# A change to a kernel

A Trainium2 kernel in raw Bass. Each change is traced through the code before it is run; then its result is given, and at the end why.

## The inputs

From the reference program:

~~~python
kernel_name = 'mk_decoder_postln_d2_seqx_r8_49f7e9'
~~~

The reference program's inputs, by name, type and shape:

~~~text
x: float32 [8, 56, 256]
ctx_2048: float32 [8, 1500, 256]
mask_BxS2_ik0: int32 [8, 1500]
L0_attn_Wq: float32 [256, 2048]
L0_attn_bq: float32 [2048]
L0_attn_Wk: float32 [256, 2048]
L0_attn_bk: float32 [2048]
L0_attn_Wv: float32 [256, 2048]
L0_attn_bv: float32 [2048]
L0_attn_Wo: float32 [2048, 256]
L0_attn_bo: float32 [256]
L0_xattn_Wq: float32 [256, 256]
L0_xattn_bq: float32 [256]
L0_xattn_Wkv: float32 [256, 512]
L0_xattn_bkv: float32 [512]
L0_xattn_Wp: float32 [256, 256]
L0_xattn_bp: float32 [256]
L0_ffn_w1: float32 [256, 256]
L0_ffn_w3: float32 [256, 256]
L0_ffn_w2: float32 [256, 256]
L0_ffn_wr: float32 [8, 256]
L1_attn_Wq: float32 [256, 256]
L1_attn_bq: float32 [256]
L1_attn_Wk: float32 [256, 256]
L1_attn_bk: float32 [256]
L1_attn_Wv: float32 [256, 256]
L1_attn_bv: float32 [256]
L1_attn_Wo: float32 [256, 256]
L1_attn_bo: float32 [256]
L1_xattn_Wq: float32 [256, 256]
L1_xattn_bq: float32 [256]
L1_xattn_Wk: float32 [256, 256]
L1_xattn_bk: float32 [256]
L1_xattn_Wv: float32 [256, 256]
L1_xattn_bv: float32 [256]
L1_xattn_Wo: float32 [256, 256]
L1_xattn_bo: float32 [256]
L1_xattn_ln_gamma: float32 [256]
L1_xattn_ln_beta: float32 [256]
L1_xattn_residual_scale: float32 []
L1_ffn_gate_weight: float32 [8, 256]
L1_ffn_gate_up_weights: float32 [8, 352, 256]
L1_ffn_down_weights: float32 [8, 256, 176]
L1_ffn_shared_gate_up: float32 [704, 256]
L1_ffn_shared_down: float32 [256, 352]
~~~

## The kernel

This version passes the check below. Parts that the changes do not touch are left out, as marked.

~~~python
from contextlib import ExitStack
import numpy as np
import concourse.bass as bass
from concourse import mybir
from concourse.alu_op_type import AluOpType as ALU
F32 = mybir.dt.float32
BF16 = mybir.dt.bfloat16
F16 = mybir.dt.float16
I16 = mybir.dt.int16
I32 = mybir.dt.int32
U32 = mybir.dt.uint32
ACT = mybir.ActivationFunctionType
AX = mybir.AxisListType
B, T, D, S = 8, 56, 256, 1500
TOKENS = B * T
TP = 2 * T
TT = TOKENS // TP
C2 = D // 128
KEYS = B * S
KP = 125
KT = KEYS // KP
H = 16
HD = D // H
# ... lines 24 to 28 left out
UNIT = 2 * KP
V_STEP = 2
UNITS = KEYS // UNIT
PAIRS = H // 2
BLOCK = 500
BLOCKS = KEYS // BLOCK
# ... lines 35 to 38 left out
CHUNKS = 4
CHUNK = KEYS // CHUNKS
CHUNK_LOADS = 6
# ... lines 42 to 47 stand in the diff
class Core:
    def __init__(self, nc, ctx):
        self.nc, self.ctx = nc, ctx
        self.held, self.used = [], []
    def sem(self, name):
        self.held.append(self.nc.alloc_semaphore(name))
        return self.held[-1]
    def clear_sems(self, pool):
        for sem in self.used:
            pool.sem_clear(sem)
    def release_sems(self):
        for sem in self.used:
            self.nc.release_semaphore(sem)
# ... lines 61 to 63 left out
    def sems(self, prefix, names):
        return {n: self.sem(f"{prefix}_{n}") for n in names.split()}
def linker(engine, sem, before=0):
    done = [before]
    def link(instruction):
        done[0] += 1
        instruction.then_inc(sem, 1)
        engine.wait_ge(sem, done[0])
# ... lines 72 to 75 left out
    for _ in range(n):
# ... lines 77 to 81 left out
        last = nc.vector.bn_stats(k.stats[:, t, :], k.sum[:, t, :])
    link(last)
    for t in range(TT):
        last = nc.vector.bn_aggr(k.mv[:, t, :], k.stats[:, t, :])
# ... lines 86 to 89 left out
        last = nc.vector.tensor_scalar(k.x_tok[:, t, :], k.sum[:, t, :], k.mv[:, t, 0:1],
                                       k.rstd[:, t:t + 1], ALU.subtract, ALU.mult)
    last.then_inc(s["x_ready"], 1)
def norm_scalar(nc, act, k, s, xT_psum):
    act.wait_ge(s["var_ready"], 1)
    nc.scalar.activation(k.std[:], k.mv[:, :, 1], ACT.Sqrt, bias=EPS).then_inc(s["std_ready"], 1)
    act.wait_ge(s["xT_psum"], 1)
    nc.scalar.activation(k.x_T[:], xT_psum, ACT.Copy).then_inc(s["xT_ready"], 1)
# ... lines 98 to 110 left out
def attention_tensor(nc, pe, k, s, score_operands, value_product, sc, pt, o, spare=None):
    for g in range(GROUPS + 3):
        if g < GROUPS:
            p, heads = g // 4, range(4 * (g % 4), 4 * (g % 4) + 4)
# ... lines 115 to 141 left out
def attention_vector(nc, dve, k, s, add_term, sc):
# ... lines 143 to 147 left out
    for g in range(GROUPS + 1):
# ... lines 149 to 157 left out
        if g >= 1:
# ... lines 159 to 163 left out
            nc.vector.tensor_tensor(k.prob[:, i % 2], k.expo[:, i % 2],
                                    bcast(k.row[:, i % 2, 8:12].unsqueeze(2), [TP, 4, TP]),
                                    ALU.mult).then_inc(s["p_ready"], 1)
def attention_scalar(nc, act, k, s, pt, o, place_output):
    for g in range(GROUPS + 3):
        if g < GROUPS:
# ... lines 170 to 172 left out
            for j in range(4):
                last = nc.scalar.activation(k.expo[:, g % 2, j], k.shift[:, g % 2, j], ACT.Exp,
                                            bias=k.row[:, g % 2, j:j + 1],
# ... lines 176 to 188 left out
def attention_buffers(nc, ctx, k):
    buffer = lambda name: ctx.enter_context(nc.sbuf_tensor(f"{name}_{k.phase}", [TP, 2, 4, TP], F32))
    k.shift, k.expo, k.prob, k.probT = buffer("shift"), buffer("expo"), buffer("prob"), buffer("probT")
    k.row = ctx.enter_context(nc.sbuf_tensor(f"row_{k.phase}", [TP, 2, 12], F32))
def layer0_attention(nc, k, d):
    k.phase = "a0"
    with ExitStack() as ctx:
        sb = lambda n, sh, dt=F32: ctx.enter_context(nc.sbuf_tensor(n, sh, dt))
# ... lines 197 to 202 left out
        k_T = sb("a0_kT", [128, H, TOKENS])
# ... lines 204 to 210 left out
        ps = ctx.enter_context(nc.psum_tensor("a0_ps", [128, 8, 512], F32))
# ... lines 212 to 215 left out
        with nc.Block() as block:
            @block.sync
            def _(sp):
                sp.dma_start(k.x_T[:], d["x_T"].rearrange("(c p) n -> p c n", p=128)).then_inc(s["x"], 16)
                for i in range(4):
                    of = slice(i * 4 * DH0, (i + 1) * 4 * DH0)
# ... lines 222 to 352 left out
    at = slice(chunk * CHUNK, (chunk + 1) * CHUNK)
# ... lines 354 to 363 left out
K_SLOTS, V_SLOTS, ROW_SLOTS = 3, 2, 3
# ... lines 365 to 377 left out
    pair, at = divmod(second(T) - BLOCKS - 2, BLOCKS)
# ... lines 379 to 387 left out
        for _ in range(SIDE_EACH):
# ... lines 389 to 393 left out
    at, n = {}, 0
    for T in range(TIMES):
# ... lines 396 to 404 left out
def layer0_cross_attention(nc, k, d):
    with ExitStack() as ctx:
        sb = lambda n, sh, dt=F32: ctx.enter_context(nc.sbuf_tensor(n, sh, dt))
        SLOTS = 6
# ... lines 409 to 438 left out
        q_heads = lambda x: x.rearrange("p t (h e) -> p (t h) e", e=HD)
# ... lines 440 to 445 left out
        row = sb("c0_row", [128, 3, 7])
        row_parts = sb("c0_rowparts", [128, 2, 7, 3], F16)
        offset = sb("c0_offset", [KP, TOKENS], F16)
        total = sb("c0_total", [KP, 32])
# ... lines 450 to 452 left out
        probs = late(KP, 5376, 2688).bitcast(F16).rearrange("p (s a n) -> p s a n", s=SLOTS, a=2)
# ... lines 454 to 458 left out
        ctx_T = late(128, 0, 896).rearrange("p (c n) -> p c n", c=C2)
# ... lines 460 to 462 left out
        bias = k.sum_all[0:TP, 2 * D:3 * D]
# ... lines 464 to 466 left out
        side_k = k_back_all[:, 0:K_SLOTS * C2 * UNIT].rearrange("p (s c n) -> p s c n", s=K_SLOTS, c=C2)
        side_v = halves_all[0:KP, 0:V_SLOTS * 2 * H * (HD + 1)]\
            .rearrange("p (s t h e) -> p s t h e", s=V_SLOTS, t=2, e=HD + 1)
        ps = ctx.enter_context(nc.psum_tensor("c0_ps", [128, 8, 512], F32))
# ... lines 471 to 479 left out
        turned = ps[:, 6:8, :].bitcast(F16).rearrange("p b (i c j n) -> p b i c j n", i=2, c=C2, j=2)
# ... lines 481 to 483 left out
        k_stored, v_stored = (s["k_st0"], s["k_st1"], s["k_st2"]), (s["v_st0"], s["v_st1"])
        y = ps[0:TP, 2:4, :].rearrange("p b (t n) -> p (b t) n", n=D)
        pv = ps[:, 3, 0:TOKENS]
# ... lines 487 to 489 left out
        def rounds(engine, step, flush=lambda r: None, after={}):
# ... lines 491 to 504 left out
        def wait_unit(engine, sem, r, u, lag=0, per_unit=1):
            if isinstance(r, int) and r * IN_LOOP + u < lag:
                return
            engine.wait_ge(sem, per_unit * (r * IN_LOOP + (u - lag + 1)))
        with nc.Block() as block:
            @block.sync
            def _(sp):
                def load_unit(m):
                    before = m - ROW_SLOTS
                    if before >= SIDE_EARLY:
                        sp.wait_ge(s["given"], place["side", 4 * before + 3] + 1)
                    elif before >= 0:
                        sp.wait_ge(s["v_given"], 2 * before + 2)
# ... lines 518 to 524 left out
                def load(r, u):
                    wait_unit(sp, cs["kv"], r, u, 3)
                    sp.dma_start(rows[:, u % 3], ctx_src[:, :, bass.ds(r * (IN_LOOP * UNIT) + u * UNIT, UNIT)])\
                        .then_inc(loaded[u % 3], 16)
# ... lines 529 to 545 left out
                def load_queries():
                    sp.wait_ge(cs["q_stored"], 16)
                    for side in range(2):
                        for j, part in enumerate(Q_PARTS):
                            if part is not None:
                                at = 64 * side + 16 * j
                                sp.dma_start(qx[at:at + 16, :, :], k.q_parts[part].rearrange(
                                    "(a b p) n -> b p a n", b=2, p=HD)[side]).then_inc(s["qx"], 16)
# ... lines 554 to 583 left out
                def load_projection():
                    sp.wait_ge(cs["v_times"], KT // V_STEP)
                    sp.dma_start(w, d["c0_Wp"].rearrange("(c p) n -> p c n", p=128)).then_inc(s["w"], 16)
                    sp.dma_start(bias, d["c0_bp"].partition_broadcast(TP)).then_inc(s["w"], 16)
                for T in range(TIMES):
                    load_in_first_pass(T)
                    for part in side_halves(T):
                        if part % 2 == 0:
                            continue
                        m, kind = part // 4, part // 2 % 2
                        if part < EARLY_PARTS:
                            sp.wait_ge(s["v_taken" if kind else "k_taken"], 2 * m + 2)
# ... lines 596 to 607 stand in the diff
                        load_projection()
                    if 0 <= second(T) < PAIRS * BLOCKS:
                        pair, at = divmod(second(T), BLOCKS)
                        if at % (BLOCKS // CHUNKS) == BLOCKS // CHUNKS - 1 and pair + 2 < PAIRS:
                            sp.wait_ge(s["scored2"], pair * KT + (at + 1) * TILES_PER_BLOCK)
                            load_keys(sp, k, pair + 2, at // (BLOCKS // CHUNKS))
                for a in range(K_SLOTS):
                    sp.wait_ge(k_stored[a], UNITS // K_SLOTS * 16)
# ... lines 616 to 618 left out
            def _(pool):
                nc.gpsimd.memset(ones_row[:], 1.0 / UNSCALE).then_inc(cs["ones_row"], 1)
                nc.gpsimd.memset(fold[:], 0.0).then_inc(s["const"], 1)
                def scale_back(r, u):
                    wait_unit(pool, cs["k_float"], r, u)
                    nc.gpsimd.tensor_tensor(
                        k_back[:, u % 3].rearrange("p j (h e) -> p j h e", e=HD),
                        k_back[:, u % 3].rearrange("p j (h e) -> p j h e", e=HD),
                        bcast(k_scale[:, u % 3, :].rearrange("p (j h) -> p j h", j=2).unsqueeze(3),
                              [KP, 2, H, HD]), ALU.mult).then_inc(cs["k_back"], 1)
# ... lines 629 to 639 left out
                for i in range(4):
                    pool.wait_ge(s["const"], i + 1)
                    of = slice((i % 2) * wide, (i % 2 + 1) * wide)
# ... lines 643 to 651 left out
                def sum_values(group):
                    pool.wait_ge(cs["v_steps"], 8 * group + 8)
                    if group == 0:
                        pool.wait_ge(cs["stored"], (UNITS // 2) * 32)
                    tiles = v_steps[:, 16 * group:16 * group + 16, :].rearrange("p (j a) n -> p j a n", a=2)
# ... lines 657 to 667 left out
                for n in range(PAIRS * KT):
                    pool.wait_ge(s["exp"], n + 1)
                    nc.gpsimd.tensor_scalar(probs[:, n % SLOTS], expo[:, n % SLOTS], ROUND_AT, 1.0,
                                            ALU.add, ALU.mult).then_inc(s["rounded"], 1)
            @block.tensor
            def _(pe):
                keep_busy(nc, k, ps[:, 7, :], 15)
                pe.wait_ge(cs["ones"], 1)
                def project(r, u):
# ... lines 677 to 679 left out
                    for kv in range(2):
                        of = slice(kv * D, (kv + 1) * D)
                        bank = ps[0:KP, 2 * (u % 3) + kv, :]
# ... lines 683 to 685 left out
                        for j in range(2):
                            for c in range(C2):
                                last = nc.tensor.matmul(bank[:, j * D:(j + 1) * D],
                                                        rows[:, u % 3, c, j * KP:(j + 1) * KP],
                                                        kv_w[:, c, of], start=False, stop=(c == C2 - 1),
                                                        skip_group_check=True)
                    last.then_inc(cs["kv"], 1)
                def turn(r, u):
                    wait_unit(pe, cs["lo"], r, u)
                    wait_unit(pe, cs["placed"], r, u, 2)
                    for i in range(2):
                        for c in range(C2):
                            for j in range(2):
                                last = nc.tensor.transpose(turned[:, u % 2, i, c, j, 0:KP],
                                                           halves[:, u % 3, i, j, c * 128:(c + 1) * 128],
                                                           k.ident_h[0:KP, 0:KP])
                    last.then_inc(cs["kT"], 1)
# ... lines 703 to 733 left out
                def first(T, t, a, n):
                    pair, at = divmod(T, BLOCKS)
                    of, q0 = slice(64 * a, 64 * a + 64), 64 * a + t * 128
# ... lines 737 to 768 left out
                def side(part):
                    m, kind, half = part // 4, part // 2 % 2, part % 2
# ... lines 771 to 775 left out
                    if part < EARLY_PARTS:
                        bank, done = ps[:, 4 + 2 * kind + half, :], s["v_given" if kind else "k_given"]
# ... lines 778 to 781 left out
                    else:
                        n = place["side", part]
                        bank, done = ring(n), s["given"]
# ... lines 785 to 795 left out
                def score(n):
                    pair, tile = divmod(n, KT)
                    if tile == 0:
                        pe.wait_ge(s["taken"], place["maxima", pair] + 1)
                    if n >= 2:
                        pe.wait_ge(s["exp"], n - 1)
                    keys = slice(tile * KP, (tile + 1) * KP)
                    for a in range(2):
                        of = slice(64 * a, 64 * a + 64)
                        last = nc.tensor.matmul(ps[0:KP, 4 + 2 * (n % 2) + a, 0:TOKENS], kx[of, pair % 2, keys],
                                                qx[of, pair, :], start=True, stop=True)
                    last.then_inc(s["scored2"], 1)
                def product(b):
                    pair, at = divmod(b, KT // 2)
                    pe.wait_ge(s["rounded"], 2 * b + 2)
                    if at == 0 and pair > 0:
                        pe.wait_ge(s["pv_sb"], pair)
                    for g in range(4):
                        n = 2 * b + g // 2
                        nc.tensor.matmul(ps[32 * g:32 * g + 32, 3, 0:TOKENS], total[:],
                                         expo[:, n % SLOTS, g % 2, :], start=(at == 0), stop=False,
                                         skip_group_check=True)
                    for g in range(4):
                        n, h = 2 * b + g // 2, 2 * pair + g % 2
                        last = nc.tensor.matmul(ps[32 * g:32 * g + HD, 3, 0:TOKENS],
                                                v_steps[:, n % KT, h * HD:(h + 1) * HD],
                                                probs[:, n % SLOTS, g % 2, :], start=False, stop=True,
                                                skip_group_check=True)
                    if at % 8 == 7:
                        if b == 7:
                            pe.wait_ge(s["vlink"], 7 * (KT // 16))
                        for g in range(4):
                            h = 2 * pair + g % 2
                            last = nc.tensor.matmul(ps[32 * g:32 * g + HD, 3, 0:TOKENS],
                                                    v_sums[:, at // 8, g // 2, h * HD:(h + 1) * HD], offset[:],
                                                    start=False, stop=True, skip_group_check=True)
                    last.then_inc(s["pv"], 1)
# ... lines 833 to 1079 left out
            def _(act):
# ... lines 1081 to 1131 left out
                def take_side_keys(j):
                    m, half = j // 2, j % 2
# ... lines 1134 to 1136 left out
                    nc.scalar.activation(side_k[:, m % K_SLOTS, half, :], ps[:, 4 + half, 0:UNIT], ACT.Identity,
                                         bias=side_bk[:, half:half + 1]).then_inc(s["k_taken"], 1)
# ... lines 1139 to 1168 left out
def route_choose(nc, link, k, gates, normalise, chosen):
# ... lines 1170 to 1174 left out
        last = nc.vector.max(r[:, t, 16:24], r[:, t, 0:8])
    link(last)
    for t in range(TT):
        last = nc.vector.max_index(k.route_at[:, t, :], r[:, t, 16:24], r[:, t, 0:8])
# ... lines 1179 to 1185 left out
    for i in range(2):
        to = (r[:, :, 8:16], gates)[i]
# ... lines 1188 to 1190 left out
    nc.vector.tensor_tensor(gates, gates, r[:, :, 8:16], ALU.add).then_inc(chosen, 1)
def layer0_mlp(nc, k, d):
    with ExitStack() as ctx:
        sb = lambda n, sh, dt=F32: ctx.enter_context(nc.sbuf_tensor(n, sh, dt))
# ... lines 1195 to 1201 left out
        ps = ctx.enter_context(nc.psum_tensor("f0_ps", [128, 8, 512], F32))
        s = k.sems("f0", "wr w1 w3 w2 layer1 logits shifted exp gates h1 h1_sb h2 h2_sb mixed mixed_sb y link zero iota " + NORM_SEMS)
        logits = ps[0:TP, 0, 0:TT * E].rearrange("p (t e) -> p t e", e=E)
        h2_ps = ps[0:TP, 3:5, :].rearrange("p b (t n) -> p (b t) n", n=D)
        with nc.Block() as block:
            @block.sync
            def _(sp):
# ... lines 1209 to 1214 left out
            def _(pool):
# ... lines 1216 to 1220 left out
            def _(pe):
# ... lines 1222 to 1258 left out
            def _(act):
                act.wait_ge(s["shifted"], 1)
                nc.scalar.activation(k.route[:, :, 8:16], k.route[:, :, 0:8], ACT.Exp).then_inc(s["exp"], 1)
# ... lines 1262 to 1267 left out
            def _(dve):
# ... lines 1269 to 1274 left out
                dve.wait_ge(s["exp"], 1)
# ... lines 1276 to 1282 left out
def layer1_attention(nc, k, d):
    k.phase = "a1"
    with ExitStack() as ctx:
        sb = lambda n, sh, dt=F32: ctx.enter_context(nc.sbuf_tensor(n, sh, dt))
        w, wo, bqk, bv, bo = k.a1_weights
        q_T = sb("a1_qT", [128, C2, TOKENS])
        k_T = sb("a1_kT", [128, C2, TOKENS])
        q_heads = sb("a1_qheads", [128, C2, 8, TOKENS])
        v = sb("a1_v", [TP, TT, D])
        term = sb("a1_term", [TP, H, TP])
# ... lines 1293 to 1296 left out
        attention_buffers(nc, ctx, k)
        ps = ctx.enter_context(nc.psum_tensor("a1_ps", [128, 8, 512], F32))
        s = k.sems("a1", "qk q_sb k_sb v v_sb q_heads const mask head_mask term o_all oT oT_sb y link "
# ... lines 1300 to 1303 left out
        slopes = [(2.0 ** (-2.0 ** -(np.log2(H) - 3))) ** (i + 1) for i in range(H)]
        with nc.Block() as block:
            @block.sync
# ... lines 1307 to 1312 stand in the diff
                nc.gpsimd.iota(place_i[:].rearrange("p (b t) -> p b t", b=2), pattern=[[0, 2], [1, T]], base=0,
                               channel_multiplier=0).then_inc(s["const"], 1)
                pool.wait_ge(s["const"], 2)
                nc.gpsimd.affine_select(out=k.head_mask[:], in_=k.head_mask[:], compare_op=ALU.is_ge, fill=0.0,
                                        base=0, pattern=[[-HD, 8]], channel_multiplier=1).then_inc(s["const"], 1)
                nc.gpsimd.tensor_copy(place[:], place_i[:]).then_inc(s["mask"], 1)
                pool.wait_ge(s["const"], 3)
                nc.gpsimd.affine_select(out=k.head_mask[:], in_=k.head_mask[:], compare_op=ALU.is_ge, fill=0.0,
                                        base=HD - 1, pattern=[[HD, 8]], channel_multiplier=-1)\
                    .then_inc(s["head_mask"], 1)
                pool.wait_ge(s["mask"], 1)
                for h in range(H):
                    nc.gpsimd.tensor_scalar(term[:, h, :], place[:], float(-(T - 1)), float(np.float32(slopes[h])),
                                            ALU.add, ALU.mult).then_inc(s["const"], 1)
                pool.wait_ge(s["const"], 3 + H)
                nc.gpsimd.affine_select(out=term[:], in_=term[:], compare_op=ALU.is_ge, fill=MASKED, base=0,
                                        pattern=[[0, H], [-1, TP]], channel_multiplier=1).then_inc(s["const"], 1)
                pool.wait_ge(s["const"], 4 + H)
                nc.gpsimd.affine_select(out=term[:, :, 0:T], in_=term[:, :, 0:T], compare_op=ALU.is_ge,
                                        fill=MASKED, base=T - 1, pattern=[[0, H], [0, T]], channel_multiplier=-1)\
# ... lines 1333 to 1335 left out
            def _(pe):
# ... lines 1337 to 1349 left out
                pe.wait_ge(s["q_heads"], C2)
# ... lines 1351 to 1370 left out
            def _(act):
                act.wait_ge(s["qk"], 1)
                for c in range(C2):
                    nc.scalar.activation(q_T[:, c, :], ps[:, c, 0:TOKENS], ACT.Identity,
                                         bias=bqk[:, 0, c:c + 1]).then_inc(s["q_sb"], 1)
                act.wait_ge(s["q_sb"], C2)
                act.wait_ge(s["head_mask"], 1)
                mask_heads(nc, k, q_heads, q_T).then_inc(s["q_heads"], 1)
# ... lines 1379 to 1384 left out
                nc.scalar.activation(o_T[:], ps[:, 0:2, 0:TOKENS], ACT.Copy).then_inc(s["oT_sb"], 1)
                norm_scalar(nc, act, k, s, ps[:, 2:4, 0:TOKENS])
            @block.vector
            def _(dve):
# ... lines 1389 to 1391 left out
                for c in range(C2):
                    nc.vector.tensor_scalar(k_T[:, c, :], ps[:, 2 + c, 0:TOKENS], bqk[:, 1, c:c + 1], None,
                                            ALU.add).then_inc(s["k_sb"], 1)
# ... lines 1395 to 1397 left out
                dve.wait_ge(s["q_sb"], C2)
                dve.wait_ge(s["head_mask"], 1)
                nc.vector.tensor_tensor(q_heads[:, 0], bcast(q_T[:, 0:1, :], [128, 8, TOKENS]),
                                        bcast(k.head_mask[:].unsqueeze(2), [128, 8, TOKENS]), ALU.mult)\
                    .then_inc(s["q_heads"], 1)
                dve.wait_ge(s["term"], 1)
                def add_term(g, out, scores):
                    h = 4 * (g % 4)
                    return nc.vector.scalar_tensor_tensor(
                        out, scores[0:TP, 0:4 * TP].rearrange("p (j t) -> p j t", j=4), 1.0 / np.sqrt(HD),
                        term[:, h:h + 4, :], ALU.mult, ALU.add)
# ... lines 1409 to 1411 left out
def mask_heads(nc, k, q_heads, q_T):
    for h in range(8):
        last = nc.scalar.activation(q_heads[:, 1, h, :], q_T[:, 1, :], ACT.Copy, scale=k.head_mask[:, h:h + 1])
    return last
def layer1_cross_attention(nc, k, d):
# ... lines 1417 to 1474 stand in the diff
                    for c in range(C2):
                        last = nc.tensor.matmul(ps[:, 2 + o, 0:TOKENS], w[:, 0, c, o * 128:(o + 1) * 128],
                                                k.x_T[:, c, :], start=(c == 0), stop=(c == C2 - 1))
# ... lines 1478 to 1530 stand in the diff
                        last = nc.tensor.matmul(y[:, t, :], ctx_T[:, c, t * TP:(t + 1) * TP], w[:, 1, c, :],
                                                start=(c == 0), stop=(c == C2 - 1))
                last.then_inc(s["y"], 1)
                norm_tensor(nc, pe, k, s, ps[:, 2:4, 0:TOKENS], ps[:, 5, :], 60)
            @block.scalar
            def _(act):
                act.wait_ge(s["q"], 1)
                act.wait_ge(s["rs"], 1)
                for c in range(C2):
                    nc.scalar.activation(q_T[:, c, :], ps[:, 2 + c, 0:TOKENS], ACT.Identity, scale=0.25,
# ... lines 1541 to 1605 stand in the diff
                def link(ins):
                    n[0] += 1
                    ins.then_inc(s["link"], 1)
                    dve.wait_ge(s["link"], n[0])
                row = lambda name: bcast(rows_of[name][0:TP, :].unsqueeze(1), [TP, TT, D])
                link(nc.vector.tensor_tensor(delta[:], y, row("bo"), ALU.add))
                link(nc.vector.tensor_scalar(delta[:], delta[:], rs[:, 0:1], None, ALU.mult))
# ... lines 1613 to 1620 left out
                for t in range(TT):
                    last = nc.vector.tensor_scalar(delta[:, t, :], delta[:, t, :], k.mv[:, t, 0:1],
                                                   k.rstd[:, t:t + 1], ALU.subtract, ALU.mult)
                link(last)
                link(nc.vector.tensor_tensor(delta[:], delta[:], row("gamma"), ALU.mult))
                link(nc.vector.tensor_tensor(delta[:], delta[:], row("beta"), ALU.add))
                link(nc.vector.tensor_copy(k.res[:], k.x_tok[:]))
                norm_vector(nc, dve, link, k, s, delta[:])
EC = E * F // 128
SC = -(-FS // 128)
def size(n):
    return min(128, FS - (n - EC) * 128) if n >= EC else 128
def attention_weights(nc, cross, own, k):
    sb = lambda ctx, n, sh, dt=F32: ctx.enter_context(nc.sbuf_tensor(n, sh, dt))
# ... lines 1635 to 1641 stand in the diff
    w, wo, bqk, bv, bo = k.a1_weights
    for i in range(3):
        sp.dma_start(w[:, i], d["a1_Wqkv"][i].rearrange("(c p) n -> p c n", p=128)).then_inc(loaded, 16)
# ... lines 1645 to 1651 left out
    sp.dma_start(bqk[:], d["c1_bqk"]).then_inc(loaded, 16)
    for n in rows_of:
        sp.dma_start(rows_of[n][:], d[f"c1_{n}"].partition_broadcast(KP)).then_inc(loaded, 16)
# ... lines 1655 to 1670 stand in the diff
                 sb("f1_wd", [128, EC + SC, D]))
def load_expert(sp, k, d, loaded, i):
    wr, wgu, sgu, wd = k.experts
    if i < 2:
        sp.dma_start(wgu[:, i], d["f1_Wgu"][i].rearrange("(c p) n -> p c n", p=128)).then_inc(loaded, 16)
    elif i < 4:
        sp.dma_start(sgu[:, i - 2], d["f1_Sgu"][i - 2].rearrange("(c p) n -> p c n", p=128)).then_inc(loaded, 16)
    elif i == 4:
        sp.dma_start(wr[:], d["f1_wr"].rearrange("(c p) n -> p c n", p=128)).then_inc(loaded, 16)
    elif i == 5:
        sp.dma_start(wd[:, 0:EC, :], d["f1_Wd"].rearrange("(c p) n -> p c n", p=128)).then_inc(loaded, 16)
    else:
        n = EC + i - 6
        at = (n - EC) * 128
        sp.dma_start(wd[0:size(n), n, :], d["f1_Sd"][at:at + size(n), :]).then_inc(loaded, 16)
EXPERT_LOADS = 6 + SC
def layer1_experts(nc, k, d):
    with ExitStack() as ctx:
        sb = lambda n, sh, dt=F32: ctx.enter_context(nc.sbuf_tensor(n, sh, dt))
# ... lines 1690 to 1696 left out
        ps = ctx.enter_context(nc.psum_tensor("f1_ps", [128, 8, 512], F32))
        s = k.sems("f1", "logits shifted exp gates gT gT_sb sel select up silu mid inner down link "
# ... lines 1699 to 1701 left out
        with nc.Block() as block:
            @block.sync
            def _(sp):
# ... lines 1705 to 1708 left out
            def _(pool):
# ... lines 1710 to 1717 left out
            def _(pe):
# ... lines 1719 to 1724 left out
                def up(n):
# ... lines 1726 to 1729 left out
                    of = sgu if n >= EC else wgu
# ... lines 1731 to 1748 left out
                def down(n):
                    pe.wait_ge(s["inner"], n + 1)
                    for t in range(TT):
                        last = nc.tensor.matmul(y[:, t, :], inner[0:size(n), n % 2, t * TP:(t + 1) * TP],
                                                wd[0:size(n), n, :], start=(n == 0 and t % 2 == 0), stop=True,
                                                skip_group_check=True)
# ... lines 1755 to 1761 left out
            def _(act):
                act.wait_ge(s["shifted"], 1)
                nc.scalar.activation(k.route[:, :, 8:16], k.route[:, :, 0:8], ACT.Exp).then_inc(s["exp"], 1)
                act.wait_ge(s["gT"], 1)
                nc.scalar.activation(gates_T[:], ps[0:E, 5, 0:TOKENS], ACT.Copy).then_inc(s["gT_sb"], 1)
# ... lines 1767 to 1773 left out
                nc.scalar.activation(k.std[:], k.mv[:, :, 1], ACT.Sqrt, bias=EPS).then_inc(s["std_ready"], 1)
            @block.vector
            def _(dve):
# ... lines 1777 to 1780 left out
                dve.wait_ge(s["exp"], 1)
                route_choose(nc, link, k, gates[:], False, s["gates"])
                for n in range(EC + SC):
# ... lines 1784 to 1789 left out
                    to = mid[0:r, :] if n < EC else inner[0:r, n % 2, :]
# ... lines 1791 to 1798 left out
def program(nc, k, d, phases=99):
    ctx = k.ctx
    sb = lambda n, sh, dt=F32: ctx.enter_context(nc.sbuf_tensor(n, sh, dt))
# ... lines 1802 to 1815 left out
    k.ident = sb("ident", [128, 128])
# ... lines 1817 to 1820 left out
    k.expert_i = sb("expert_i", [TP, E], I32)
    k.expert = sb("expert", [TP, E])
# ... lines 1823 to 1830 stand in the diff
        for n, sublayer in enumerate(sublayers[:phases]):
            if n in (1, 3):
                k.retire_sems()
            if n in (2, 4):
# ... lines 1835 to 1840 stand in the diff
                k.kx_floats = k.kx[:, 1, :].bitcast(F32)
# ... lines 1842 to 1851 stand in the diff
         for n, v in arrays.items()}
    d["out"] = nc.dram_tensor("out", (TOKENS, D), F32, kind="ExternalOutput").ap()
    with ExitStack() as ctx:
        program(nc, Core(nc, ctx), d, phases)
def layout(inputs):
# ... lines 1857 to 1860 left out
    out = {
        "x": x, "x_T": x.T, "ctx_T": a["ctx_2048"].reshape(KEYS, D).T,
        "mask": a["mask_BxS2_ik0"].reshape(KT, KP).T,
# ... lines 1864 to 1893 left out
~~~

## The check

Each version is built for the chip and then run in the instruction-level simulator with its race detector on. The run must end, and the outputs must be finite and agree with the reference within bounds. A version can fail by a data race, a semaphore race, a deadlock, NaN or inf, wrong values, a read of memory that it has not written, or a refusal by the build. The simulator fills memory that was never written with NaN and refuses most reads of bytes that still belong to an earlier tile.

## Change 1, to the kernel above

~~~diff
--- before.py
+++ after.py
@@ -42,6 +42,9 @@
 SPLIT_SCALE = 16.0
 UNSCALE = 1.0 / (SPLIT_SCALE * SPLIT_SCALE)
 ROUND_AT = 1024.0
+HALF = S // 2
+HALF_TILES = HALF // KP
+HALF_UNITS = HALF // UNIT
 K_PARTS = (0, 1, None, 0)
 Q_PARTS = (0, 0, None, 1)
 MAX_ROW = 32
@@ -596,12 +599,14 @@
                         else:
                             sp.wait_ge(s["taken"], place["side", part] + 1)
                         if kind == 0:
-                            sp.dma_start(k.k1_T.rearrange("(c p) n -> p c n", p=128)[:, :, m * UNIT:(m + 1) * UNIT],
-                                         side_k[:, m % K_SLOTS]).then_inc(k_stored[m % K_SLOTS], 16)
+                            at = m % HALF_UNITS * UNIT
+                            sp.dma_start(k.k1_T[m // HALF_UNITS][:, :, at:at + UNIT], side_k[:, m % K_SLOTS])\
+                                .then_inc(k_stored[m % K_SLOTS], 16)
                         else:
                             if m + ROW_SLOTS < UNITS:
                                 load_unit(m + ROW_SLOTS)
-                            sp.dma_start(k.v1.rearrange("(t p) n -> p t n", p=KP)[:, 2 * m:2 * m + 2, :],
+                            at = m % HALF_UNITS * 2
+                            sp.dma_start(k.v1[m // HALF_UNITS][:, at:at + 2, :],
                                          side_v[:, m % V_SLOTS].rearrange("p t h e -> p t (h e)"))\
                                 .then_inc(v_stored[m % V_SLOTS], 16)
                     if T == 2 * BLOCKS:
@@ -1307,6 +1312,8 @@
             def _(sp):
                 for n in range(4):
                     load_half(sp, k, n)
+                for i in range(EXPERT_LOADS):
+                    load_expert(sp, k, d, k.experts_loaded, i)
             @block.gpsimd
             def _(pool):
                 nc.gpsimd.memset(k.head_mask[:], 1.0).then_inc(s["const"], 1)
@@ -1417,58 +1424,40 @@
     with ExitStack() as ctx:
         sb = lambda n, sh, dt=F32: ctx.enter_context(nc.sbuf_tensor(n, sh, dt))
         TILES = S // KP
+        BUFFERS, CLIPPED, PROBS = 3, 3, 4
+        TWOS = KT // 2
         w, bqk, rows_of, rs, mask_i = k.c1_weights
         q_T = sb("c1_qT", [128, C2, TOKENS])
         q_heads = sb("c1_qheads", [128, C2, 8, TOKENS])
         k_T, v = k.c1_kv
-        clipped = sb("c1_clipped", [KP, 2, H * T])
-        probs = sb("c1_probs", [KP, 3, H * T])
+        clipped = sb("c1_clipped", [KP, CLIPPED, H * T])
+        probs = sb("c1_probs", [KP, PROBS, H * T])
         attend = sb("c1_attend", [KP, 2, KT])
         acc_sb = sb("c1_acc", [128, 4 * T])
         sums = sb("c1_sums", [T, 4, H])
-        out = sb("c1_out", [T, 2, D])
+        out = sb("c1_out", [T, D])
         ctx_T = sb("c1_ctxT", [128, C2, TOKENS])
         delta = sb("c1_delta", [TP, TT, D])
         ps = ctx.enter_context(nc.psum_tensor("c1_ps", [128, 8, 512], F32))
-        s = k.sems("c1", "experts q q_sb q_heads zero attend scored "
+        s = k.sems("c1", "q q_sb q_heads zero attend scored "
                    "clip exp pv link acc_sb turned rows merged ctx_out y rs var2 std2 " + NORM_SEMS)
         y = ps[0:TP, 0:2, :].rearrange("p b (t n) -> p (b t) n", n=D)
-        def sequences(engine, tile, later=(), at_end=()):
-            def sequence(b, parity):
-                for i in range(TILES):
-                    tile(b, parity, i)
-                    for after, work in later:
-                        if i == after and b > 0:
-                            work(b - 1, 1 - parity)
-            for b in range(B):
-                sequence(b, b % 2)
-            for work in at_end:
-                work()
-            for _, work in later:
-                work(B - 1, 1)
+        acc = ps[:, 6, 0:4 * T]
+        turned = ps[0:T, 7, :].rearrange("p (h e) -> p h e", e=32)
         def since(engine, sem, n, lag):
-            if isinstance(n, int) and n < lag:
-                return
-            engine.wait_ge(sem, n + (1 - lag))
-        def before(n):
-            return n // TILES, n // TILES % 2, n % TILES
+            if n >= lag:
+                engine.wait_ge(sem, n + (1 - lag))
         def column(h):
-            return 8 * (h % 8 // 4) + 4 * (h // 8) + h % 4
-        def acc(parity):
-            return ps[:, 6 + parity, 0:4 * T]
-        def turned(parity):
-            return ps[0:T, parity, :].rearrange("p (h e) -> p h e", e=32)
+            return 8 * (h // 2 % 2) + 4 * (h % 8 // 4) + 2 * (h // 8) + h % 2
+        def bank(n, half):
+            return ps[0:KP, 2 * (n % BUFFERS) + half, :]
         with nc.Block() as block:
             @block.sync
             def _(sp):
-                def load(n):
+                for n in range(4, 2 * B):
                     sp.wait_ge(s["pv"], (n - 3) * HALF_TILES)
                     load_half(sp, k, n)
-                for n in range(4, 2 * B):
-                    load(n)
-                    if n - 4 < EXPERT_LOADS:
-                        load_expert(sp, k, d, s["experts"], n - 4)
-                sp.wait_ge(s["experts"], 16 * EXPERT_LOADS)
+                sp.wait_ge(k.experts_loaded, 16 * EXPERT_LOADS)
             @block.tensor
             def _(pe):
                 for o in range(C2):
@@ -1478,53 +1467,71 @@
                 last.then_inc(s["q"], 1)
                 keep_busy(nc, k, ps[:, 5, :], 24)
                 pe.wait_ge(s["zero"], 1)
-                def product(b, parity, i):
-                    n = b * TILES + i
-                    since(pe, s["exp"], n, 0)
-                    if i == 0:
-                        since(pe, s["acc_sb"], b, 2)
-                    for n in range(4):
+                pe.wait_ge(s["q_heads"], C2)
+                def score(n, group, c):
+                    b, i = divmod(n, TILES)
+                    half, at = divmod(i, HALF_TILES)
+                    of, heads = slice(32 * group, 32 * group + 32), slice(2 * group, 2 * group + 2)
+                    to = 2 * T * (2 * (group // 2) + c)
+                    return nc.tensor.matmul(
+                        bank(n, group % 2)[:, to:to + 2 * T].rearrange("p (h t) -> p h t", h=2),
+                        k_T[of, b % 2, half, c, at * KP:(at + 1) * KP],
+                        q_heads[of, c, heads, b * T:(b + 1) * T], start=True, stop=True)
+                def score_two(m):
+                    n = 2 * m
+                    b, i = divmod(n, TILES)
+                    if i % HALF_TILES == 0:
+                        pe.wait_ge(k.half_loaded[2 * (b % 2) + i // HALF_TILES], 32 * (b // 2 + 1))
+                    since(pe, s["clip"], n + 1, BUFFERS)
+                    for swapped in range(2):
+                        for c in range(C2):
+                            score(n + swapped, 0, c)
+                            score(n + swapped, 1, c)
+                            score(n + 1 - swapped, 2, c)
+                            last = score(n + 1 - swapped, 3, c)
+                    last.then_inc(s["scored"], 2)
+                def product(n):
+                    b, i = divmod(n, TILES)
+                    pe.wait_ge(s["exp"], n + 1)
+                    if i == 0 and b > 0:
+                        pe.wait_ge(s["acc_sb"], b)
+                    for a in range(4):
                         for g in range(4):
-                            h = 4 * n + g
-                            last = nc.tensor.matmul(acc(parity)[32 * g:32 * g + HD + 1, n * T:(n + 1) * T],
-                                                    v[:, parity, i, h, :],
-                                                    probs[:, i % 3, column(h) * T:(column(h) + 1) * T],
-                                                    start=(i == 0 and n == 0), stop=True, skip_group_check=True)
+                            h = 4 * a + g
+                            last = nc.tensor.matmul(acc[32 * g:32 * g + HD + 1, a * T:(a + 1) * T],
+                                                    v[:, b % 2, i, h, :],
+                                                    probs[:, n % PROBS, column(h) * T:(column(h) + 1) * T],
+                                                    start=(i == 0 and a == 0), stop=True, skip_group_check=True)
                     last.then_inc(s["pv"], 1)
-                def tile(b, parity, i):
-                    n = b * TILES + i
-                    if i % HALF_TILES == 0:
-                        pe.wait_ge(k.half_loaded[2 * parity + i // HALF_TILES], 32 * (b // 2 + 1))
-                    if n == 0:
-                        pe.wait_ge(s["q_heads"], C2)
-                    since(pe, s["clip"], n, 2)
-                    for c in range(C2):
-                        for a in range(2):
-                            of, heads = slice(64 * a, 64 * a + 64), slice(4 * a, 4 * a + 4)
-                            last = nc.tensor.matmul(
-                                ps[0:KP, 2 + 2 * (i % 2) + a, c * 4 * T:(c + 1) * 4 * T].rearrange(
-                                    "p (h t) -> p h t", h=4),
-                                k_T[of, parity, c, i * KP:(i + 1) * KP], q_heads[of, c, heads, bass.ds(b * T, T)],
-                                start=True, stop=True)
-                    last.then_inc(s["scored"], 1)
-                    if n >= 2:
-                        product(*before(n - 2))
-                def turn(b, parity):
+                def turn(b):
                     pe.wait_ge(s["acc_sb"], b + 1)
-                    since(pe, s["ctx_out"], b, 2)
-                    for n in range(4):
-                        last = nc.tensor.matmul(ps[0:T, parity, n * 128:(n + 1) * 128],
-                                                acc_sb[:, n * T:(n + 1) * T], k.ident[:], start=True, stop=True)
+                    if b >= 1:
+                        pe.wait_ge(s["ctx_out"], b)
+                    for a in range(4):
+                        last = nc.tensor.matmul(ps[0:T, 7, a * 128:(a + 1) * 128],
+                                                acc_sb[:, a * T:(a + 1) * T], k.ident[:], start=True, stop=True)
                     last.then_inc(s["turned"], 1)
-                def merge(b, parity):
+                def merge(b):
                     pe.wait_ge(s["rows"], b + 1)
                     for c in range(C2):
-                        last = nc.tensor.matmul(ps[:, parity, c * T:(c + 1) * T],
-                                                out[:, parity, c * 128:(c + 1) * 128], k.ident[0:T, 0:T],
+                        last = nc.tensor.matmul(ps[:, 7, c * T:(c + 1) * T],
+                                                out[:, c * 128:(c + 1) * 128], k.ident[0:T, 0:T],
                                                 start=True, stop=True)
                     last.then_inc(s["merged"], 1)
-                sequences(pe, tile, ((4, turn), (7, merge)), (lambda: product(*before(KT - 2)),
-                                                              lambda: product(*before(KT - 1))))
+                for m in range(TWOS):
+                    b, i = divmod(2 * m, TILES)
+                    score_two(m)
+                    if m >= 2:
+                        product(2 * m - 4)
+                        product(2 * m - 3)
+                    if i == 6 and b > 0:
+                        turn(b - 1)
+                    if i == 10 and b > 0:
+                        merge(b - 1)
+                for n in range(KT - 4, KT):
+                    product(n)
+                turn(B - 1)
+                merge(B - 1)
                 pe.wait_ge(s["ctx_out"], B)
                 for t in range(TT):
                     for c in range(C2):
@@ -1541,65 +1548,73 @@
                                          bias=bqk[:, 0, c:c + 1]).then_inc(s["q_sb"], 1)
                 act.wait_ge(s["q_sb"], C2)
                 mask_heads(nc, k, q_heads, q_T).then_inc(s["q_heads"], 1)
-                act.wait_ge(s["attend"], 2)
-                def tile(b, parity, i):
-                    n = b * TILES + i
-                    since(act, s["clip"], n, 0)
-                    since(act, s["pv"], n, 3)
-                    at = bass.ds(n, 1)
-                    nc.scalar.activation(probs[:, i % 3], clipped[:, i % 2], ACT.Exp,
-                                         scale=attend[:, 0, at], bias=attend[:, 1, at]).then_inc(s["exp"], 1)
-                def merge(b, parity):
+                def keep(b):
+                    act.wait_ge(s["pv"], b * TILES + TILES)
+                    if b >= 1:
+                        act.wait_ge(s["turned"], b)
+                    nc.scalar.activation(acc_sb[:], acc, ACT.Copy).then_inc(s["acc_sb"], 1)
+                def merge(b):
                     act.wait_ge(s["merged"], b + 1)
-                    nc.scalar.activation(ctx_T[:, :, bass.ds(b * T, T)],
-                                         ps[:, parity, 0:C2 * T].rearrange("p (c t) -> p c t", c=C2),
+                    nc.scalar.activation(ctx_T[:, :, b * T:(b + 1) * T],
+                                         ps[:, 7, 0:C2 * T].rearrange("p (c t) -> p c t", c=C2),
                                          ACT.Copy).then_inc(s["ctx_out"], 1)
-                sequences(act, tile, ((8, merge),))
+                for n in range(KT):
+                    b, i = divmod(n, TILES)
+                    act.wait_ge(s["clip"], n + 1)
+                    since(act, s["pv"], n, PROBS)
+                    nc.scalar.activation(probs[:, n % PROBS], clipped[:, n % CLIPPED], ACT.Exp)\
+                        .then_inc(s["exp"], 1)
+                    if i == 2 and b > 0:
+                        keep(b - 1)
+                    if i == 11 and b > 0:
+                        merge(b - 1)
+                keep(B - 1)
+                merge(B - 1)
                 act.wait_ge(s["var2"], 1)
                 nc.scalar.activation(k.std[:], k.mv[:, :, 1], ACT.Sqrt, bias=EPS).then_inc(s["std2"], 1)
                 norm_scalar(nc, act, k, s, ps[:, 2:4, 0:TOKENS])
             @block.vector
             def _(dve):
-                nc.vector.memset(ps[:, 6:8, :], 0.0).then_inc(s["zero"], 1)
+                nc.vector.memset(ps[:, 6, :], 0.0).then_inc(s["zero"], 1)
                 nc.vector.tensor_scalar(bqk[:, 0, :], bqk[:, 0, :], 0.25, None, ALU.mult).then_inc(s["rs"], 1)
                 nc.vector.tensor_scalar(rs[:], rs[:], 0.0, 0.3, ALU.max, ALU.min).then_inc(s["rs"], 1)
                 nc.vector.tensor_scalar(attend[:, 0, :], mask_i[:], 0.5, None, ALU.is_gt).then_inc(s["attend"], 1)
                 dve.wait_ge(s["attend"], 1)
-                nc.vector.tensor_scalar(attend[:, 1, :], attend[:, 0, :], 50.0, -50.0, ALU.mult, ALU.add)\
+                nc.vector.tensor_scalar(attend[:, 1, :], attend[:, 0, :], 100.0, -50.0, ALU.mult, ALU.add)\
                     .then_inc(s["attend"], 1)
                 dve.wait_ge(s["q_sb"], C2)
                 nc.vector.tensor_tensor(q_heads[:, 0], bcast(q_T[:, 0:1, :], [128, 8, TOKENS]),
                                         bcast(k.head_mask[:].unsqueeze(2), [128, 8, TOKENS]), ALU.mult)\
                     .then_inc(s["q_heads"], 1)
-                def tile(b, parity, i):
-                    n = b * TILES + i
-                    since(dve, s["scored"], n, 0)
-                    since(dve, s["exp"], n, 2)
-                    nc.vector.tensor_scalar(clipped[:, i % 2].rearrange("p (c n) -> p c n", c=C2),
-                                            ps[0:KP, 2 + 2 * (i % 2):4 + 2 * (i % 2), 0:TOKENS], -50.0, 50.0,
-                                            ALU.max, ALU.min).then_inc(s["clip"], 1)
-                def keep(b, parity):
-                    dve.wait_ge(s["pv"], b * TILES + TILES)
-                    since(dve, s["turned"], b, 1)
-                    nc.vector.tensor_copy(acc_sb[:], acc(parity)).then_inc(s["acc_sb"], 1)
-                def normalise(b, parity):
+                dve.wait_ge(s["attend"], 2)
+                def normalise(b):
                     dve.wait_ge(s["turned"], b + 1)
                     n = [0]
                     def link(ins):
                         n[0] += 1
                         ins.then_inc(s["link"], 1)
                         dve.wait_ge(s["link"], b * 5 + n[0])
-                    total = turned(parity)[:, :, HD]
+                    total = turned[:, :, HD]
                     link(nc.vector.reciprocal(sums[:, 0, :], total))
                     link(nc.vector.tensor_tensor(sums[:, 1, :], sums[:, 0, :], total, ALU.mult))
                     link(nc.vector.tensor_scalar(sums[:, 2, :], sums[:, 1, :], 1e-8, None, ALU.add))
                     link(nc.vector.reciprocal(sums[:, 3, :], sums[:, 2, :]))
                     link(nc.vector.tensor_tensor(sums[:, 1, :], sums[:, 0, :], sums[:, 3, :], ALU.mult))
-                    since(dve, s["merged"], b, 2)
+                    if b >= 1:
+                        dve.wait_ge(s["merged"], b)
                     nc.vector.tensor_tensor(
-                        out[:, parity].rearrange("p (h e) -> p h e", e=HD), turned(parity)[:, :, 0:HD],
+                        out[:].rearrange("p (h e) -> p h e", e=HD), turned[:, :, 0:HD],
                         bcast(sums[:, 1, :].unsqueeze(2), [T, H, HD]), ALU.mult).then_inc(s["rows"], 1)
-                sequences(dve, tile, ((2, keep), (5, normalise)))
+                for n in range(KT):
+                    b, i = divmod(n, TILES)
+                    dve.wait_ge(s["scored"], n - n % 2 + 2)
+                    since(dve, s["exp"], n, CLIPPED)
+                    nc.vector.tensor_scalar(clipped[:, n % CLIPPED].rearrange("p (a n) -> p a n", a=2),
+                                            ps[0:KP, 2 * (n % BUFFERS):2 * (n % BUFFERS) + 2, 0:TOKENS], -50.0,
+                                            attend[:, 1, n:n + 1], ALU.max, ALU.min).then_inc(s["clip"], 1)
+                    if i == 8 and b > 0:
+                        normalise(b - 1)
+                normalise(B - 1)
                 dve.wait_ge(s["y"], 1)
                 n0 = B * 5
                 n = [n0]
@@ -1635,7 +1650,7 @@
     k.c1_weights = (sb(cross, "c1_w", [128, 2, C2, D]), sb(cross, "c1_bqk", [128, 2, C2]),
                     {n: sb(cross, f"c1_{n}", [KP, D]) for n in ("bo", "gamma", "beta")},
                     sb(cross, "c1_rs", [TP, 1]), sb(cross, "c1_maski", [KP, KT], I32))
-    k.c1_kv = (sb(cross, "c1_kT", [128, 2, C2, S]), sb(cross, "c1_v", [KP, 2, S // KP, H, HD + 1]))
+    k.c1_kv = (sb(cross, "c1_kT", [128, 2, 2, C2, HALF]), sb(cross, "c1_v", [KP, 2, S // KP, H, HD + 1]))
     k.a1_weights = (sb(own, "a1_w", [128, 3, C2, D]), sb(own, "a1_wo", [128, C2, D]),
                     sb(own, "a1_bqk", [128, 2, C2]), sb(own, "a1_bv", [TP, D]), sb(own, "a1_bo", [TP, D]))
 def load_attention(sp, k, d, loaded):
@@ -1655,16 +1670,12 @@
     sp.dma_start(rs[:], d["c1_scale"].partition_broadcast(TP)).then_inc(loaded, 16)
     sp.dma_start(mask_i[:], d["mask"]).then_inc(loaded, 16)
     return 7 + 5 + len(rows_of)
-HALF = S // 2
-HALF_TILES = HALF // KP
 def load_half(sp, k, n):
     k_T, v = k.c1_kv
     parity, half = n // 2 % 2, n % 2
-    keys, tiles = slice(half * HALF, (half + 1) * HALF), slice(half * HALF_TILES, (half + 1) * HALF_TILES)
-    sp.dma_start(k_T[:, parity, :, keys], k.k1_T.rearrange("(c p) n -> p c n", p=128)[:, :, n * HALF:(n + 1) * HALF])\
-        .then_inc(k.half_loaded[n % 4], 16)
-    sp.dma_start(v[:, parity, tiles].rearrange("p t h e -> p t (h e)"), k.v1.rearrange("(t p) n -> p t n", p=KP)[
-        :, n * HALF_TILES:(n + 1) * HALF_TILES, :]).then_inc(k.half_loaded[n % 4], 16)
+    tiles = slice(half * HALF_TILES, (half + 1) * HALF_TILES)
+    sp.dma_start(k_T[:, parity, half], k.k1_T[n]).then_inc(k.half_loaded[n % 4], 16)
+    sp.dma_start(v[:, parity, tiles].rearrange("p t h e -> p t (h e)"), k.v1[n]).then_inc(k.half_loaded[n % 4], 16)
 def expert_weights(nc, ctx, k):
     sb = lambda n, sh: ctx.enter_context(nc.sbuf_tensor(n, sh, F32))
     k.experts = (sb("f1_wr", [128, C2, E]), sb("f1_wgu", [128, 2, C2, E * F]), sb("f1_sgu", [128, 2, C2, FS]),
@@ -1823,8 +1834,8 @@
     k.head_mask = sb("head_mask", [128, 8])
     k.q_parts = nc.dram_tensor("q_parts", (2, D, TOKENS), F16).ap()
     k.k_parts = nc.dram_tensor("k_parts", (2, D, KEYS), F16).ap()
-    k.k1_T = nc.dram_tensor("k1_T", (D, KEYS), F32).ap()
-    k.v1 = nc.dram_tensor("v1", (KEYS, H * (HD + 1)), F32).ap()
+    k.k1_T = nc.dram_tensor("k1_T", (2 * B, 128, C2, HALF), F32).ap()
+    k.v1 = nc.dram_tensor("v1", (2 * B, KP, HALF_TILES, H * (HD + 1)), F32).ap()
     sublayers = [layer0_attention, layer0_cross_attention, layer0_mlp,
                  layer1_attention, layer1_cross_attention, layer1_experts]
     with ExitStack() as cross, ExitStack() as own:
@@ -1835,6 +1846,7 @@
                 k.release_sems()
             if n == 3:
                 k.half_loaded = [k.sem(f"c1_half{i}") for i in range(4)]
+                k.experts_loaded = k.sem("experts")
             if n == 1:
                 k.v_scale = cross.enter_context(nc.sbuf_tensor("v_scale", [KP, D], F32))
                 k.kx = cross.enter_context(nc.sbuf_tensor("kx", [128, 2, KEYS], F16))
@@ -1842,10 +1854,10 @@
                 k.kx_loaded = [[k.sem(f"kx_loaded{slot}{c}") for c in range(CHUNKS)] for slot in range(2)]
             if n == 2:
                 cross.close()
+                expert_weights(nc, ctx, k)
                 attention_weights(nc, ctx, own, k)
             if n == 4:
                 own.close()
-                expert_weights(nc, ctx, k)
             sublayer(nc, k, d)
 def build(nc, arrays, phases=99):
     d = {n: nc.dram_tensor(f"in_{n}", v.shape, mybir.dt.from_np(v.dtype), kind="ExternalInput").ap()
~~~

### Trace

1. The diff, hunk by hunk.
- Constants: HALF = 750 and HALF_TILES = 6, moved to the top; HALF_UNITS = 750/250 = 3, added there.
- Layer 0 stores: `k.k1_T` and `k.v1` are addressed by half sequence.
- a1 sync: expert loads are issued here, on `k.experts_loaded`.
- c1 setup: `clipped` 3 slots, `probs` 4, one `out`; banks 0-5 hold scores, 6 `acc`, 7 `turned` and merge; new `column`.
- c1 tensor: `score_two` on four 32-row groups; `scored` rises by 2.
- c1 scalar: takes over `keep`; Exp without scale or bias.
- c1 vector: memset of bank 6 only; clip with a pointer upper bound.
- `c1_kT`, `load_half` and the DRAM shapes follow the half layout.
- `program`: expert buffers are allocated at n == 2, and the semaphore at n == 3.

2. DRAM layout. UNITS = 48, so `m // HALF_UNITS` runs 0..15, matching 2*B = 16. Unit 0 goes to columns 0:250 of half 0; unit 4 to 250:500 of half 1; unit 47 to 500:750 of half 15. The values use `at = m % 3 * 2`, tiles 0-1, 2-3, 4-5. Key 250m + 125t + p lands at [m//3][p, at+t], which is where tile `i` of a half is read. Shapes agree: [128, 2, 250] and [125, 2, 272] stored, [128, 2, 750] and [125, 6, 272] loaded. Reusing the name `at` is harmless, since `pair, at = divmod(...)` assigns it again before its later use.

3. Half loads. For n = 4 the wait is `pv` >= 6: products 0..5 are done, and each followed its own score, so both k_T and v of half 0 are free. For n = 15 it is 72, and half 11 held tiles 66..71. Each semaphore gets two increments of 16 per load, and the tensor engine waits for 32*(b//2+1) at i = 0 and 6. The Trainium skill says that only the full count proves a DMA landed; a full 32 is awaited before a later load can be issued on that semaphore, so partial counts cannot mix.

4. Head order. In `score`, rows 32*group hold heads 2*group and 2*group+1 of chunk c. The output is half `group % 2`, block `2*(group//2)+c`, then h % 2. For h = 13: c = 1, group 2, half 0, block 3, giving column 7. `column(13)` = 8*(6%2) + 4*(5//4) + 2*1 + 1 = 7. For h = 2: group 1, giving 8 both ways. The map agrees.

5. Score banks. `since(pe, s["clip"], n + 1, 3)` waits for clip >= n-1. At n = 2, clip >= 1 frees tile 0, whose banks tile 3 takes; tile 2 is fresh. At n = 94, clip >= 93 frees tiles 91 and 92, needed by 94 and 95. Before tile 0, banks 2 and 3 held q; `q_heads` >= 2 follows both readers through `q_sb`. Vector waits `scored` >= n - n%2 + 2, so 2 for tiles 0 and 1, and 96 for 95.

6. Do row groups collide? With swapped = 0, groups 0, 1 write tile n and groups 2, 3 write tile n+1: four different banks. With swapped = 1 they exchange. At the boundary `score(n+1, 2, 1)` is followed, one matmul later, by `score(n+1, 0, 0)` into the same bank from another row tile, with no wait. The Trainium skill gives start and end in program order for matmuls, yet also says different row tiles must not write one bank at the same time. Group 0 must first finish its own `score(n, 0, 1)`, issued just before, so an overlap could only be a few nanoseconds. The columns are disjoint, so no order of these writes changes a value; whether the simulator flags this pair of one queue is not shown. The suspicion stays open.

7. The -50/50 clip. `attend[:, 1]` becomes 50 or -50. A masked key clips to -50 and yields exp(-50), as scale 0 and bias -50 did; an attended key clips to ±50. Vector itself waits `attend` >= 2 before reading it. The operand is fp32 [KP, 1] beside an immediate and one PSUM input, which is a legal form.

8. Clipped and probs. Clip n waits exp >= n-2, so tile n-3 was read. Exp n waits pv >= n-3, so product n-4 is done. Product n waits exp n+1. Slots 3 and 4 match these lags.

9. Bank 6. The zero memset is awaited by `zero`. Product of i = 0, a = 0 carries start for each quadrant g, clearing that quadrant's bits; a = 1..3 then overwrite and later tiles add. Rows 17..31 of each quadrant keep the zeros, so `acc_sb` is finite. `keep(b)` waits pv >= 12b+12, and the next sequence's product waits `acc_sb` >= b+1. No other access falls between. Overwriting `acc_sb` needs `turned` >= b.

10. Bank 7 carries four uses per sequence: turn, normalise, merge, copy. Turn waits `ctx_out` >= b, normalise waits `turned` >= b+1, merge waits `rows` >= b+1 (its last PSUM read), and the copy waits `merged`. It needs no memset: turn fills [0:56, 0:512] and merge writes all rows it lets be read. `out` with one slot is guarded by `merged` >= b. Each link is present.

11. Could the engines block each other? Around b = 1: tensor at m = 7 scores 14, 15, then products 10, 11. Scalar does exp 14 (pv >= 11, from product 10), then keep(0) waits pv >= 12, from product 11, whose exp is earlier. At m = 8, product 12 needs exp 13 and acc_sb 1, both reachable. Turn(0) is at m = 9; vector normalises after clip 20, whose score is m = 10; merge(0) is after m = 11, whose clip >= 21 is met before normalise. Scalar's merge(0) follows exp 23, scored at m = 11. At the end products 92..95, keep(7), turn(7), normalise(7), merge(7) follow in order. No cycle.

12. Expert loads. The semaphore is made after the n == 3 `retire_sems`, like `half_loaded`. The buffers sit below `own` in allocation, so `own.close()` does not touch them. The final wait is 16 * EXPERT_LOADS in c1, before the experts layer. They now coexist with the a1 and MLP buffers; F and FS are left out, so no total can be formed. Visible c1 growth is 3584 + 3584 - 1024 bytes.

13. Remaining legality: start partitions 0, 32, 64, 96 are allowed row tiles. `then_inc(s["scored"], 2)` is a new form; the Trainium skill lists compute increments as 1, and the builder's answer is not shown. Being one increment, it is met in full or not at all.

14. Weighing: every lag, slot, layout and mask closes. The riskiest new access is the swap boundary in step 6; only matmul program order and disjoint columns cover it, and it is a possible rather than certain fault. Behind it come the increment of 2 and the unseen space total. The forecast is that the version passes.

Verdict before the run: it passes the check (chance of passing: 66 in 100).

### Result

The version failed with a data race.

~~~text
PsumBankConflict: PSUM bank conflict (core 0): PE WRITE(c1_ps) and the earlier PE WRITE(c1_ps) both use PSUM bank 2, partitions 0-31, and nothing orders them: the earlier instruction is PE instruction #8402 and engine PE is only synchronized with PE instructions through #8371. PSUM collision: two Tensor Engine matmuls from different row tiles (stationary operands at SBUF partitions 64 and 0, tiling mode 32x128) write the same PSUM bank quadrant (partitions 0-124 and 0-124) without ordering. The PE array runs different row tiles of one tiling mode concurrently; on trn2 this is NRT error 1004 (PSUM_COLLISION) at 4 or more fp32 columns per matmul and silently wrong sums at 1-2 columns.
Prior Instruction I-21184 :  PE Matmult out=[dt.float32@c1_ps_set+1360:[[4096, 125], [1, 112]]] in=[dt.float32@c1_qheads_set+464128:[[7168, 32], [448, 2], [1, 56]], dt.float32@c1_kT_set+384875:[[6000, 32], [1, 125]]] start_tensor_calc=True stop_tensor_calc=True tile_size=(32, 128) tile_position=(64, 0) 
Current Instruction I-21186 :  PE Matmult out=[dt.float32@c1_ps_set+1024:[[4096, 125], [1, 112]]] in=[dt.float32@c1_qheads_set:[[7168, 32], [448, 2], [1, 56]], dt.float32@c1_kT_set+125:[[6000, 32], [1, 125]]] start_tensor_calc=True stop_tensor_calc=True tile_size=(32, 128) tile_position=(0, 0) 
~~~

## Trying a fix

Step 6 found it: I-21184 is `score(1, 2, 1)`, row tile 64, columns 336-447 of bank 2; I-21186 is `score(1, 0, 0)`, row tile 0, columns 0-111. The two passes of `score_two` need a completion wait between them; disjoint columns and queue order do not suffice.

~~~diff
--- before.py
+++ after.py
@@ -1485,4 +1485,6 @@
                     since(pe, s["clip"], n + 1, BUFFERS)
                     for swapped in range(2):
+                        if swapped:
+                            pe.wait_ge(s["scored"], n + 1)
                         for c in range(C2):
                             score(n + swapped, 0, c)
@@ -1490,5 +1492,5 @@
                             score(n + 1 - swapped, 2, c)
                             last = score(n + 1 - swapped, 3, c)
-                    last.then_inc(s["scored"], 2)
+                        last.then_inc(s["scored"], 1)
                 def product(n):
                     b, i = divmod(n, TILES)
~~~

Each pass now raises `scored` by 1, so pair m reaches n+1, then n+2. The tensor engine waits for n+1 before any row tile changes banks; vector still waits for the even count n+2. Reuse by later pairs is ordered by `clip`. The wait is on the engine's own earlier matmul, so no cycle arises, and no space is added. The first pair failed, so a fault in later tiles could still show; the traced lags speak against that. Chance of passing: 82 in 100.

The patched version passed the check.

The run confirms the repair in the simulator; the patched version was not run on a chip. The patch cures the fault: the second pass starts only after the first pass's matmuls have completed. It gives up their overlap and the single increment of 2, and adds no semaphore. The even counts keep the vector engine's wait unchanged. No other printed line needs the same repair.

## Why change 1 failed

The rule is in the message and in the prohibition stated in step 6: two row tiles of one tiling mode may not write one bank and quadrant at once, and software must order them. Before the change each 64-row group had a bank of its own, `2 + 2 * (i % 2) + a`. By the message's account a chip is harmed too, since 112 columns exceed 4; this kernel on a chip is not run.

The trace in hindsight. Step 6 found the exact boundary, then weakened it on grounds that do not order the two writes. "Group 0 must first finish its own `score(n, 0, 1)`, issued just before" does not help: that matmul is four places earlier, and finishing it puts group 0's next matmul behind its own stream, not behind group 2's, which starts later.

"A few nanoseconds" is no defence, since the rule allows no unordered overlap. "Disjoint columns" protects nothing either, since the collision goes by bank and quadrant, not by address. Step 6 stated the prohibition and still treated the matter as one of values. Every `score_two` meets this boundary in four banks, so step 14's "possible rather than certain" ranked it too low.

Step 13's doubt about `then_inc(s["scored"], 2)` was not the fault: the failing version got past the build and into the simulator with that line. The patched version replaces it with two increments of 1, for a place to wait between the passes.

To carry over. When matmuls run in row tiles, list for each PSUM bank and 32-partition quadrant the start partitions of the stationary operands that write it. Wherever the row tile changes there within one tiling mode, the earlier write must be ordered to complete before the later one, by a wait on its completion, an explicit drain, or a chain of waits such as the one through `clip`; neither queue order nor disjoint columns suffices.
